# Linear cross-attention followed by an expert-choice mixture-of-experts feed-forward block

A Trainium2 kernel in raw Bass, and a series of changes to it. Each change is traced through the code, then its result is given.

The kernel first forms a key-value product for each of eight batches, then takes 16 tiles of 128 tokens through query normalisation, softmax, attention, projection, a residual and a second normalisation, and finally routes tokens to experts, gathers them, applies the expert layers and scatters the result back by an accumulating DMA. Each engine runs a list of stages through `steps`: at step i a stage with lag l handles tile i - l, first unrolled, then in a `Fori` of two steps per trip, then unrolled again. Most per-tile buffers have two halves chosen by tile parity `p`, and `r` counts the earlier tiles of that half. The eight PSUM banks are shared out by role, for example `W` for the projection and `X` for the transposed rows and router logits. Order between engines comes only from semaphores, whose counts are mostly written as functions of the batch, tile or expert index.

## The inputs

The reference program's inputs, by name, type and shape:

~~~text
x: float32 [8, 256, 256]
ctx_1024: float32 [8, 120, 256]
L0_xattn_Wq: float32 [256, 512]
L0_xattn_Wkv: float32 [256, 1024]
L0_xattn_null_kv: float32 [2, 64]
L0_xattn_ln_q_g: float32 [512]
L0_xattn_ln_q_b: float32 [512]
L0_xattn_ln_out_g: float32 [512]
L0_xattn_ln_out_b: float32 [512]
L0_xattn_Wout: float32 [512, 256]
L0_ffn_norm_weight: float32 [256]
L0_ffn_router_w: float32 [8, 256]
L0_ffn_router_b: float32 [8]
L0_ffn_fc1_w: float32 [8, 1024, 256]
L0_ffn_fc1_b: float32 [8, 1024]
L0_ffn_fc2_w: float32 [8, 256, 1024]
L0_ffn_fc2_b: float32 [8, 256]
~~~

## The kernel

This version passes the check below. Parts that the changes do not touch are left out, as marked.

~~~python
from contextlib import ExitStack
import concourse.bass as bass
from concourse import mybir
ALU = mybir.AluOpType
ACT = mybir.ActivationFunctionType
AX = mybir.AxisListType
F32 = mybir.dt.float32
F32R = mybir.dt.float32r
BF16 = mybir.dt.bfloat16
I32 = mybir.dt.int32
U32 = mybir.dt.uint32
P = 128
EPS = 1e-5
TOP_BIT = 30
FAR = 999.0
def steps(eng, n, stages, between=None):
    lag = max(l for l, _ in stages)
    head = lag + 2
    pairs = (n - max(0, *(-l for l, _ in stages)) - head) // 2
    def step(i):
        for l, stage in stages:
            if 0 <= i - l < n:
                stage(i - l, (i - l) % 2, (i - l) // 2)
    for i in range(head):
        step(i)
    if between:
        between()
    if pairs > 1:
        with eng.Fori(0, pairs) as j:
            for h in range(2):
                for l, stage in stages:
                    first = head + h - l
                    stage(2 * j + first, first % 2, j + first // 2)
    else:
        pairs = 0
    for i in range(head + 2 * pairs, n + lag):
        step(i)
def at_least(eng, sem, value):
    if isinstance(value, int) and value <= 0:
        return
    eng.wait_ge(sem, value)
def wait_apart(eng, sem, value, passes):
    at_least(eng, sem, value)
    if not isinstance(value, int):
        eng.sem_inc(passes)
def xattn_experts(nc, a, out, xn_dram):
    NB, NX, H = 8, 256, 256
    M = a["ctxT"].shape[-1]
    M1 = M + 1
    INNER = a["wq"].shape[-1]
    HEADS, HD = 8, INNER // 8
    C = INNER // P
    KH = H // P
    T = NB * NX
    NT = T // P
    E = a["w1T"].shape[0]
    FF = a["w1T"].shape[-1]
    FC = FF // P
    CAP = T // E
    CS = CAP // P
    ET = E * NT
    assert ET == P and CS == 2
    ctx = ExitStack()
    with ctx:
        def sb(name, shape, dt=F32):
            return ctx.enter_context(nc.sbuf_tensor(name, shape, dt))
        attention = ExitStack()
        def sba(name, shape, dt=F32):
            return attention.enter_context(nc.sbuf_tensor(name, shape, dt))
        def pb(name):
            return ctx.enter_context(nc.psum_tensor(name, [P, 512], F32))
        def sem(name):
            return ctx.enter_context(nc.semaphore(name))
        def sem2(name):
            return [sem(name + "_even"), sem(name + "_odd")]
        const = sb("const", [P, 5, P])
# ... lines 77 to 97 left out
        nm1 = sb("nm1", [P, 2, 1])
        x1 = sb("x1", [P, 2, H])
        xn = sb("xn", [P, 2, H])
        logit = sb("logit", [P, E, NT])
        lmax = sb("lmax", [P, NT])
        lsum = sb("lsum", [P, NT])
        lrec = sb("lrec", [P, NT])
        prob = sb("prob", [P, E, NT])
        probT = sb("probT", [P, P])
        hits = sb("hits", [P, 3, P], BF16)
# ... lines 108 to 118 left out
        slot = sb("slot", [P, P])
        gate = sb("gate", [P, E, NT])
        gsum = sb("gsum", [P, NT])
        grec = sb("grec", [P, NT])
        gres = sb("gres", [P, ET])
        list5 = sb("list5", [P, ET, 5], BF16)
        ghm = sb("ghm", [P, 2, CS])
        ge = sb("ge", [P, 2, CS])
        fields = sb("fields", [P, NT, 5], BF16)
        listed = sb("listed", [P, 2, CS, 5])
        idx = sb("idx", [P, 2, CS], I32)
# ... lines 130 to 176 left out
        attention.close()
        onehot = sb("onehot", [P, NT, CAP], BF16)
        xe = sb("xe", [P, 2, CS, H])
        xeT_hi = sb("xeT_hi", [P, KH, CAP], F32R)
# ... lines 181 to 193 left out
        s_const = sem("s_const")
        s_ctx = sem2("s_ctx")
        s_k = sem("s_k")
        s_v = sem("s_v")
# ... lines 198 to 204 left out
        s_kv = sem("s_kv")
        s_x = sem2("s_x")
        s_xr = sem2("s_xr")
        s_eps = sem("s_eps")
        s_sq = sem("s_sq")
        s_var = sem("s_var")
        s_q = sem("s_q")
        s_rq = sem("s_rq")
        s_u = sem("s_u")
        s_zb = sem("s_zb")
        s_qmax = sem("s_qmax")
        s_qe = sem("s_qe")
        s_qrec = sem("s_qrec")
        s_qT = sem("s_qT")
        s_qTs = sem("s_qTs")
        s_o = sem("s_o")
        s_os = sem("s_os")
        s_ostat = sem("s_ostat")
        s_ro = sem("s_ro")
        s_oT = sem("s_oT")
        s_oTs = sem("s_oTs")
        s_w = sem("s_w")
        s_xb = sem("s_xb")
        s_x1 = sem("s_x1")
        s_x1stat = sem("s_x1stat")
        s_r1 = sem("s_r1")
        s_xn = sem("s_xn")
        s_xst = sem2("s_xst")
        s_xnT = sem("s_xnT")
        s_xnTs = sem("s_xnTs")
        s_lg = sem("s_lg")
        s_logit = sem("s_logit")
        s_sm = sem("s_sm")
        s_lexp = sem("s_lexp")
        s_pT = sem("s_pT")
        s_bit = sem("s_bit")
        s_cnt = sem("s_cnt")
        s_mT = sem("s_mT")
        s_rank = sem("s_rank")
        s_sel = sem("s_sel")
        s_oh = sem("s_oh")
        s_il = sem("s_il")
        s_idx = sem("s_idx")
        s_xe = sem2("s_xe")
        s_xeT = sem("s_xeT")
        s_xes = sem("s_xes")
        s_w1 = sem("s_w1")
        s_w2 = sem("s_w2")
        s_w1h = sem("s_w1h")
        s_w2h = sem("s_w2h")
# ... lines 255 to 262 left out
        s_ys = sem("s_ys")
        s_sc = sem2("s_sc")
        s_pass_dve, s_pass_pool, s_pass_sp = sem("s_pass_dve"), sem("s_pass_pool"), sem("s_pass_sp")
        G = FC // 2
        def quarter(w, p, j):
            w = w[:] if p is None else w[:, p]
            rows, cols = w.shape[1], w.shape[2]
            if rows == KH:
                return w[:, j // 2, (j % 2) * (cols // 2):(j % 2 + 1) * (cols // 2)]
            return w[:, 2 * j:2 * j + 2, :]
        def bcast(ap, n):
            return ap.rearrange("(a n) -> a n", a=1).to_broadcast([P, n])
        PREP_BIAS = 1 + C
        PREP_GAIN = PREP_BIAS + 3 * KH + 1 + C
        PREP_DONE = PREP_GAIN + 1 + C + KH
        CONSTS = 9
        SM_PROB = 5
        ROUNDS = TOP_BIT // 2
        masks = bank[4][:, :].bitcast(BF16)
        SEL_RANKS, SEL_DONE = 2, 14
        def bit_counted(k):
            return 2 + 6 * k + 3
        BIT_MASKS = bit_counted(ROUNDS - 1) + 5
# ... lines 286 to 293 left out
        def _(sp):
            def ctx_load(b, p, r):
                wait_apart(sp, s_v, b - 1, s_pass_sp)
                sp.dma_start(cT[:, p], a["ctxT"][b]).then_inc(s_ctx[p], 16)
            def w_load(e, p, r):
                wait_apart(sp, s_w1l, 4 * e, s_pass_sp)
                sp.dma_start(w1[:], a["w1T"][e]).then_inc(s_w1, 16)
                wait_apart(sp, s_w2l, 4 * e, s_pass_sp)
                sp.dma_start(w2[:], a["w2T"][e]).then_inc(s_w2, 16)
            def x_load(t, p, r):
                wait_apart(sp, s_eps, 3 * (t - 1), s_pass_sp)
                wait_apart(sp, s_q, t - 1, s_pass_sp)
                sp.dma_start(xT[:, p], a["xT"][r][:, :, p * P:(p + 1) * P]).then_inc(s_x[p], 16)
                sp.dma_start(xs[:, p], a["x"][r][p * P:(p + 1) * P, :]).then_inc(s_x[p], 16)
            ctx_load(0, 0, 0)
            for dst, src in early:
                sp.dma_start(dst, src).then_inc(s_in, 16)
            for p in range(2):
                sp.dma_start(vs[M:M1, p, :], a["nullv"]).then_inc(s_null, 16)
            ctx_load(1, 1, 0)
            for dst, src in middle:
                sp.dma_start(dst, src).then_inc(s_mid, 16)
            for t in range(2):
                x_load(t, t, 0)
            for dst, src in late:
                sp.dma_start(dst, src).then_inc(s_late, 16)
            w_load(0, 0, 0)
            steps(sp, NB - 2, [(0, lambda b, p, r: ctx_load(b + 2, p, r + 1))])
            def xr_load(t, p, r):
                wait_apart(sp, s_x1, t - 1, s_pass_sp)
                sp.dma_start(xr[:, p], a["x"][r][p * P:(p + 1) * P, :]).then_inc(s_xr[p], 16)
            def x_store(t, p, r):
                sp.wait_ge(s_x1, t + 1)
                sp.dma_start(out[r][p * P:(p + 1) * P, :], x1[:, p]).then_inc(s_xst[p], 16)
                sp.wait_ge(s_xn, t + 1)
                sp.dma_start(xn_dram[r][p * P:(p + 1) * P, :], xn[:, p]).then_inc(s_xst[p], 16)
            steps(sp, NT, [(0, lambda t, p, r: None if isinstance(t, int) and t < 2 else x_load(t, p, r)),
                           (3, xr_load), (6, x_store)])
            steps(sp, E - 1, [(0, lambda e, p, r: w_load(e + 1, 1 - p, r + p))])
        @block.tensor
        def _(pe):
            K, V, TK, CKV = bank[0], bank[1], bank[2], bank[3]
            mean_q, mean_o, bias_o = bank[4], bank[5], bank[6]
            def k_and_v(b, p, r):
                pe.wait_ge(s_ctx[p], 16 * (r + 1))
                at_least(pe, s_kexp, b)
                for c in range(C):
                    for k in range(KH):
                        mm = pe.matmul(K[:, c * M:(c + 1) * M], wk[:, k, c * P:(c + 1) * P], cT[:, p, k, :],
                                       start=(k == 0), stop=(k == KH - 1))
                mm.then_inc(s_k, 1)
                at_least(pe, s_vs, b)
                for k in range(KH):
                    mm = pe.matmul(V[0:M, :], cT[:, p, k, :], wv[:, k, :], start=(k == 0), stop=(k == KH - 1))
                mm.then_inc(s_v, 1)
            def k_turn(b, p, r):
                pe.wait_ge(s_kexp, b + 1)
                at_least(pe, s_keTs, b)
                for c in range(C):
                    mm = pe.transpose(TK[0:M1, c * P:(c + 1) * P], kexp[:, p, c, :], ident)
                mm.then_inc(s_keT, 1)
            def k_times_v(b, p, r):
                pe.wait_ge(s_keTs, b + 1)
                pe.wait_ge(s_vs, b + 1)
                at_least(pe, s_kv, b)
                for c in range(C):
                    mm = pe.matmul(CKV[:, c * P:(c + 1) * P], keT[:, c * P:(c + 1) * P],
                                   vs[:, p, c * P:(c + 1) * P], start=True, stop=True)
                mm.then_inc(s_ctxkv, 1)
# ... lines 363 to 376 left out
            pe.wait_ge(s_null, 32)
            steps(pe, NB, [(1, k_turn), (0, k_and_v), (1, k_times_v)], weight_means)
            Q, O = bank[0:2], bank[2:4]
            TQ, TO, W, X = bank[4:8]
            def queries(t, p, r):
                pe.wait_ge(s_x[p], 32 * (r + 1))
                at_least(pe, s_u, t - 1)
                for k in range(KH):
                    mm = pe.matmul(Q[p][:, :], xT[:, p, k, :], wq[:, k, :], start=(k == 0), stop=(k == KH - 1))
                mm.then_inc(s_q, 1)
            def q_turn(t, p, r):
                pe.wait_ge(s_qe, t + 1)
                at_least(pe, s_qTs, t)
                for c in range(C):
                    mm = pe.transpose(TQ[:, c * P:(c + 1) * P], zq[:, p, c * P:(c + 1) * P], ident)
                mm.then_inc(s_qT, 1)
            def attend(t, p, r):
                pe.wait_ge(s_qTs, t + 1)
                if isinstance(t, int) and t < 2:
                    pe.wait_ge(s_kv, NB)
                at_least(pe, s_os, t - 1)
                for c in range(C):
                    mm = pe.matmul(O[p][:, c * P:(c + 1) * P], qT[:, c * P:(c + 1) * P], kv[:, r, c, :],
                                   start=True, stop=True)
                mm.then_inc(s_o, 1)
            def o_turn(t, p, r):
                pe.wait_ge(s_os, t + 1)
                at_least(pe, s_oTs, t)
                for c in range(C):
                    mm = pe.transpose(TO[:, c * P:(c + 1) * P], os_[:, p, c * P:(c + 1) * P], ident)
                mm.then_inc(s_oT, 1)
            def project(t, p, r):
                pe.wait_ge(s_oTs, t + 1)
                at_least(pe, s_x1, t)
                for c in range(C):
                    mm = pe.matmul(W[:, 0:H], oT[:, c * P:(c + 1) * P], wo[:, c, :],
                                   start=(c == 0), stop=(c == C - 1))
                mm.then_inc(s_w, 1)
            def xn_turn(t, p, r):
                pe.wait_ge(s_xn, t + 1)
                at_least(pe, s_logit, t)
                for k in range(KH):
                    mm = pe.transpose(X[:, k * P:(k + 1) * P], xn[:, p, k * P:(k + 1) * P], ident)
                mm.then_inc(s_xnT, 1)
            def route(t, p, r):
                pe.wait_ge(s_xnTs, t + 1)
                for k in range(KH):
                    mm = pe.matmul(X[:, H:H + E], xnT[:, k * P:(k + 1) * P], rw[:, k, :],
                                   start=(k == 0), stop=(k == KH - 1))
                mm.then_inc(s_lg, 1)
            pe.wait_ge(s_kexp, NB)
            pe.wait_ge(s_vs, NB)
            pe.wait_ge(s_prep, PREP_DONE)
            steps(pe, NT, [(5, xn_turn), (2, q_turn), (3, o_turn), (0, queries), (2, attend), (3, project),
                           (5, route)])
            SEL = bank[0]
            pe.wait_ge(s_sm, SM_PROB)
            pe.transpose(SEL[:, 0:P], prob[:].rearrange("p e t -> p (e t)"), ident).then_inc(s_pT, 1)
            for k in range(ROUNDS):
                pe.wait_ge(s_bit, bit_counted(k))
                pe.matmul(bank[1][:, 0:4], groupb, count[:], start=True, stop=True).then_inc(s_cnt, 1)
            pe.wait_ge(s_bit, BIT_MASKS)
            for m in range(2):
                mm = pe.transpose(masks[:, m * P:(m + 1) * P], mask[:, m, :], identb)
            mm.then_inc(s_mT, 1)
            pe.wait_ge(s_sel, SEL_RANKS)
            pe.matmul(bank[2][:, 0:P], upperb, maskT[:, 0, :], start=True, stop=False)
            pe.matmul(bank[2][:, 0:P], rowsb[:, 0, :], beforeb, start=False, stop=True).then_inc(s_rank, 1)
            pe.matmul(bank[3][:, 0:P], upperb, maskT[:, 1, :], start=True, stop=False)
            pe.matmul(bank[3][:, 0:P], rowsb[:, 1, :], beforeb, start=False, stop=False)
            pe.matmul(bank[3][:, 0:P], rowsb[:, 0, :], groupb, start=False, stop=True).then_inc(s_rank, 1)
            LIST, XE = bank[0], bank[1]
            HB, Y = bank[2:6], bank[6:8]
            def lists(e, p, r):
                pe.wait_ge(s_oh, (NT + 1) * (e + 1))
                at_least(pe, s_idx, 4 * e)
                for s in range(CS):
                    for t in range(NT):
                        mm = pe.matmul(LIST[:, 5 * s:5 * s + 5], onehot[:, t, s * P:(s + 1) * P],
                                       fields[:, t, :],
                                       start=(t == 0), stop=(t == NT - 1))
                mm.then_inc(s_il, 1)
            def xe_turn(e, p, r):
                pe.wait_ge(s_xe[p], 32 * (r + 1))
                at_least(pe, s_xes, 2 * KH * e)
                for s in range(CS):
                    for k in range(KH):
                        mm = pe.transpose(XE[:, k * CAP + s * P:k * CAP + (s + 1) * P],
                                          xe[:, p, s, k * P:(k + 1) * P], ident)
                mm.then_inc(s_xeT, 1)
# ... lines 467 to 493 left out
            pe.wait_ge(s_sel, SEL_DONE)
            steps(pe, E, [(0, lists), (1, first), (1, lambda e, p, r: second(0, e, p)), (0, xe_turn),
                          (1, lambda e, p, r: second(1, e, p))])
        @block.vector
        def _(dve):
            K, CKV = bank[0], bank[3]
# ... lines 500 to 535 left out
            def k_max(b, p, r):
                dve.wait_ge(s_k, b + 1)
                at_least(dve, s_kexp, b - 1)
                dve.tensor_reduce(nkmax0[:, p, :], K[:, 0:C * M].rearrange("q (c m) -> q c m", c=C), AX.X,
                                  ALU.max, negate=True).then_inc(s_kneg, 1)
                dve.wait_ge(s_kneg, 3 * b + 1)
                dve.tensor_tensor(nkmax[:, p, :], nkmax0[:, p, :], nnullk[:], ALU.min).then_inc(s_kneg, 1)
                dve.wait_ge(s_kneg, 3 * b + 2)
                dve.tensor_tensor(nulld[:, p, :], nkmax[:, p, :], nullk[:], ALU.add).then_inc(s_kneg, 1)
            def kv_scale(b, p, r):
                if isinstance(b, int) and b == 0:
                    dve.wait_ge(s_const, CONSTS)
                dve.wait_ge(s_kexp, b + 1)
                dve.tensor_tensor(ksum[:, p, :], ksum[:, p, :], kexp[:, p, :, M], ALU.add).then_inc(s_ksum, 1)
                dve.wait_ge(s_ksum, 2 * b + 1)
                dve.reciprocal(krec[:, p, :], ksum[:, p, :]).then_inc(s_ksum, 1)
                dve.wait_ge(s_ksum, 2 * b + 2)
                dve.wait_ge(s_ctxkv, b + 1)
                for h in range(2):
                    part = slice(h * HD, (h + 1) * HD)
                    ins = dve.scalar_tensor_tensor(
                        out=kv[part, b, :, part],
                        in0=CKV[part, :].rearrange("q (c d) -> q c d", c=C)[:, :, part], scalar=8.0,
                        in1=krec[part, p, :].unsqueeze(2).to_broadcast([HD, C, HD]),
                        op0=ALU.mult, op1=ALU.mult)
                ins.then_inc(s_kv, 1)
            steps(dve, NB, [(0, k_max), (1, kv_scale)], weights)
            Q, O = bank[0:2], bank[2:4]
            W, X = bank[6:8]
            heads = "q (h d) -> q h d"
            def x_stats(t, p, r):
                dve.wait_ge(s_x[p], 32 * (r + 1))
                dve.bn_stats(statx[:, p, :], xs[:, p, :]).then_inc(s_eps, 1)
                wait_apart(dve, s_eps, 3 * t + 1, s_pass_dve)
                dve.bn_aggr(mvx[:, p, :], statx[:, p, :]).then_inc(s_eps, 1)
                dve.wait_ge(s_eps, 3 * t + 2)
                dve.tensor_scalar(epsx[:, p, :], mvx[:, p, 1:2], EPS, EPS, ALU.add, ALU.mult).then_inc(s_eps, 1)
            def q_var(t, p, r):
                dve.wait_ge(s_sq, t + 1)
                dve.wait_ge(s_eps, 3 * t + 3)
                at_least(dve, s_rq, t - 1)
                dve.scalar_tensor_tensor(out=varq[:, p, :], in0=sumsq[:, p, :], scalar=1.0 / INNER,
                                         in1=epsx[:, p, :], op0=ALU.mult, op1=ALU.add).then_inc(s_var, 1)
            def q_norm(t, p, r):
                dve.wait_ge(s_rq, t + 1)
                at_least(dve, s_qT, t - 1)
                dve.scalar_tensor_tensor(out=zq[:, p, :], in0=Q[p][:, :], scalar=rq[:, p, :], in1=gq[:],
                                         op0=ALU.mult, op1=ALU.mult).then_inc(s_u, 1)
            def q_max(t, p, r):
                dve.wait_ge(s_zb, t + 1)
                at_least(dve, s_qe, t - 1)
                dve.tensor_reduce(nqmax[:, p, :], zq[:, p, :].rearrange(heads, d=HD), AX.X, ALU.max, negate=True)\
                   .then_inc(s_qmax, 1)
            def q_rec(t, p, r):
                dve.wait_ge(s_qe, t + 1)
                dve.reciprocal(qrec[:, p, :], qsum[:, p, :]).then_inc(s_qrec, 1)
            def o_scale(t, p, r):
                dve.wait_ge(s_o, t + 1)
                dve.wait_ge(s_qrec, t + 1)
                at_least(dve, s_oT, t - 1)
                at_least(dve, s_ro, t - 1)
                dve.tensor_tensor(os_[:, p, :].rearrange(heads, d=HD), O[p][:, :].rearrange(heads, d=HD),
                                  qrec[:, p, :].unsqueeze(2).to_broadcast([P, HEADS, HD]), ALU.mult)\
                   .then_inc(s_os, 1)
                dve.wait_ge(s_os, t + 1)
                dve.bn_stats(stato[:, p, :], os_[:, p, :]).then_inc(s_ostat, 1)
                wait_apart(dve, s_ostat, 3 * t + 1, s_pass_dve)
                dve.bn_aggr(mvo[:, p, :], stato[:, p, :]).then_inc(s_ostat, 1)
                dve.wait_ge(s_ostat, 3 * t + 2)
                dve.tensor_scalar(varo[:, p, :], mvo[:, p, 1:2], EPS, None, ALU.add).then_inc(s_ostat, 1)
            def residual(t, p, r):
                dve.wait_ge(s_w, t + 1)
                dve.wait_ge(s_ro, t + 1)
                dve.wait_ge(s_xb, t + 1)
                at_least(dve, s_r1, 2 * (t - 1))
                at_least(dve, s_xn, t - 1)
                at_least(dve, s_xst[p], 32 * r)
                dve.scalar_tensor_tensor(out=x1[:, p, :], in0=W[:, 0:H], scalar=ro[:, p, :], in1=xr[:, p, :],
                                         op0=ALU.mult, op1=ALU.add).then_inc(s_x1, 1)
                dve.wait_ge(s_x1, t + 1)
                dve.bn_stats(stat1[:, p, :], x1[:, p, :]).then_inc(s_x1stat, 1)
                wait_apart(dve, s_x1stat, 3 * t + 1, s_pass_dve)
                dve.bn_aggr(mv1[:, p, :], stat1[:, p, :]).then_inc(s_x1stat, 1)
                dve.wait_ge(s_x1stat, 3 * t + 2)
                dve.tensor_scalar(var1[:, p, :], mv1[:, p, 1:2], 1.0 + EPS, EPS * EPS, ALU.mult, ALU.add)\
                   .then_inc(s_x1stat, 1)
            def take_logits(t, p, r):
                dve.wait_ge(s_lg, t + 1)
                dve.tensor_tensor(logit[:, :, t], X[:, H:H + E],
                                  rb[:], ALU.add).then_inc(s_logit, 1)
            dve.wait_ge(s_late, 16 * len(late))
            dve.wait_ge(s_prep, PREP_DONE)
            steps(dve, NT, [(1, q_norm), (4, residual), (1, q_max), (0, x_stats), (0, q_var), (2, q_rec),
                            (2, o_scale), (5, take_logits)])
            by_tile = "q e t -> q t e"
            dve.wait_ge(s_logit, NT)
            dve.tensor_reduce(lmax[:], logit[:].rearrange(by_tile), AX.X, ALU.max).then_inc(s_sm, 1)
            dve.wait_ge(s_sm, 1)
            dve.tensor_tensor(logit[:], logit[:], lmax[:].unsqueeze(1).to_broadcast([P, E, NT]), ALU.subtract)\
               .then_inc(s_sm, 1)
            dve.wait_ge(s_lexp, 1)
            dve.tensor_reduce(lsum[:], prob[:].rearrange(by_tile), AX.X, ALU.add).then_inc(s_sm, 1)
            dve.wait_ge(s_sm, 3)
            dve.reciprocal(lrec[:], lsum[:]).then_inc(s_sm, 1)
            dve.wait_ge(s_sm, 4)
            dve.tensor_tensor(prob[:], prob[:], lrec[:].unsqueeze(1).to_broadcast([P, E, NT]), ALU.mult)\
               .then_inc(s_sm, 1)
            dve.wait_ge(s_pT, 1)
            dve.tensor_copy(probT[:], bank[0][:, 0:P]).then_inc(s_bit, 1)
            dve.tensor_copy(trial[:, 0, :], more[:, 0, :]).then_inc(s_bit, 1)
            for k in range(ROUNDS):
                now, nxt = trial[:, k % 2, :], trial[:, (k + 1) % 2, :]
                dve.wait_ge(s_bit, bit_counted(k) - 3)
                with nc.allow_low_precision("counts up to 128 are exact in bfloat16"):
                    for j in range(1, 4):
                        dve.tensor_scalar(hits[:, j - 1, :], probT[:], now[:, j:j + 1].bitcast(F32), 0.0, ALU.is_ge,
# ... lines 652 to 682 left out
            def one_hots(e, tiles):
                at_least(dve, s_il, e)
                for t in tiles:
                    dve.tensor_scalar(onehot[:, t, :], slotsb[:], slot[:, bass.ds(e * NT + t, 1)], None,
                                      ALU.is_equal).then_inc(s_oh, 1)
            def take_fields(e, p, r):
                at_least(dve, s_il, e)
                dve.tensor_copy(fields[:], list5[:, bass.ds(e * NT, NT), :]).then_inc(s_oh, 1)
            flat = gate[:].rearrange("q e t -> q (e t)")
            dve.scalar_tensor_tensor(out=flat, in0=slot[:], scalar=CAP - 0.5,
# ... lines 693 to 704 left out
            dve.wait_ge(s_sel, 9)
            dve.tensor_tensor(gate[:], gate[:], grec[:].unsqueeze(1).to_broadcast([P, E, NT]), ALU.mult)\
               .then_inc(s_sel, 1)
            one_hots(0, range(8, 10))
# ... lines 709 to 719 left out
            LIST, XE, Y = bank[0], bank[1], bank[6:8]
            def take_lists(e, p, r):
                dve.wait_ge(s_il, e + 1)
                at_least(dve, s_sc[p], 32 * r)
                dve.tensor_copy(listed[:, p, :, :], LIST[:, 0:5 * CS].rearrange("q (s f) -> q s f", f=5))\
                   .then_inc(s_idx, 1)
                dve.wait_ge(s_idx, 4 * e + 1)
                dve.tensor_tensor(idx[:, p, :], listed[:, p, :, 0], listed[:, p, :, 1], ALU.add).then_inc(s_idx, 1)
                dve.tensor_tensor(ghm[:, p, :], listed[:, p, :, 2], listed[:, p, :, 3], ALU.add).then_inc(s_idx, 1)
                dve.wait_ge(s_idx, 4 * e + 3)
                dve.tensor_tensor(ge[:, p, :], ghm[:, p, :], listed[:, p, :, 4], ALU.add).then_inc(s_idx, 1)
            def split_xe(e, p, r):
                dve.wait_ge(s_xeT, e + 1)
                at_least(dve, s_h, G * e)
                for k in range(KH):
                    dve.tensor_scalar(xeT_hi[:, k, :], XE[:, k * CAP:(k + 1) * CAP], nw[:, k:k + 1], None,
                                      ALU.mult).then_inc(s_xes, 1)
                for k in range(KH):
                    dve.wait_ge(s_xes, 2 * KH * e + k + 1)
                    dve.scalar_tensor_tensor(out=xeT_lo[:, k, :], in0=XE[:, k * CAP:(k + 1) * CAP],
                                             scalar=nw[:, k:k + 1], in1=xeT_hi[:, k, :].bitcast(F32),
                                             op0=ALU.mult, op1=ALU.subtract).then_inc(s_xes, 1)
            def split_hm(e, g):
                dve.wait_ge(s_hmh, G * e + g + 1)
                dve.tensor_tensor(hm_lo[:, 2 * g:2 * g + 2, :], hm[:, 2 * g:2 * g + 2, :],
                                  hm_hi[:, 2 * g:2 * g + 2, :].bitcast(F32), ALU.subtract).then_inc(s_hml, 1)
            def w1_low(e, p, r):
                if isinstance(e, int) and e < 2:
                    return
                for j in range(4):
                    dve.wait_ge(s_w1h, 4 * e + j + 1)
                    dve.tensor_tensor(quarter(w1_lo, p, j), quarter(w1, None, j),
                                      quarter(w1_hi, p, j).bitcast(F32), ALU.subtract).then_inc(s_w1l, 1)
            def add_bias(s, e, p):
                dve.wait_ge(s_y, CS * e + s + 1)
                if s == 0:
                    at_least(dve, s_ys, CS * (e - 1))
                dve.tensor_tensor(yb[:, p, s, :], Y[s][:, 0:H], b2[:, e, :], ALU.add).then_inc(s_yb, 1)
            stages = [(0, take_lists)]
            for g in range(G):
                stages += [(1, lambda e, p, r, g=g: split_hm(e, g)),
                           (-1, lambda e, p, r, g=g: one_hots(e, range(2 * g, 2 * g + 2)))]
            stages += [(1, lambda e, p, r: add_bias(0, e, p)), (-1, lambda e, p, r: one_hots(e, range(2 * G, NT))),
                       (-1, take_fields), (0, split_xe), (1, lambda e, p, r: add_bias(1, e, p)), (-1, w1_low)]
            dve.wait_ge(s_sel, SEL_DONE)
            take_fields(0, 0, 0)
            steps(dve, E, stages)
        @block.scalar
        def _(act):
            K, V, TK = bank[0], bank[1], bank[2]
            def k_exp(b, p, r):
                act.wait_ge(s_kneg, 3 * (b + 1))
                at_least(act, s_keT, b - 1)
                at_least(act, s_ksum, 2 * (b - 1))
                for c in range(C):
                    act.activation(kexp[:, p, c, 0:M], K[:, c * M:(c + 1) * M], ACT.Exp,
                                   bias=nkmax[:, p, c:c + 1], accum_out=ksum[:, p, c:c + 1])
                act.activation(kexp[:, p, :, M], nulld[:, p, :], ACT.Exp).then_inc(s_kexp, 1)
            def v_copy(b, p, r):
                act.wait_ge(s_v, b + 1)
                at_least(act, s_ctxkv, b - 1)
                act.activation(vs[0:M, p, :], V[0:M, :], ACT.Copy).then_inc(s_vs, 1)
            def keT_copy(b, p, r):
                act.wait_ge(s_keT, b + 1)
                at_least(act, s_ctxkv, b)
                act.activation(keT[:], TK[0:M1, :], ACT.Copy).then_inc(s_keTs, 1)
            act.wait_ge(s_null, 32)
            steps(act, NB, [(1, keT_copy), (0, k_exp), (0, v_copy)])
            Q = bank[0:2]
            TQ, TO, W, X = bank[4:8]
            def q_squares(t, p, r):
                act.wait_ge(s_q, t + 1)
                at_least(act, s_var, t - 1)
                act.activation(squares[:, p, :], Q[p][:, :], ACT.Square, accum_out=sumsq[:, p, :]).then_inc(s_sq, 1)
            def q_exp(t, p, r):
                act.wait_ge(s_qmax, t + 1)
                at_least(act, s_qrec, t - 1)
                for h in range(HEADS):
                    part = zq[:, p, h * HD:(h + 1) * HD]
                    ins = act.activation(part, part, ACT.Exp, bias=nqmax[:, p, h:h + 1],
                                         accum_out=qsum[:, p, h:h + 1])
                ins.then_inc(s_qe, 1)
            def qT_copy(t, p, r):
                act.wait_ge(s_qT, t + 1)
                at_least(act, s_o, t)
                act.activation(qT[:], TQ[:, :], ACT.Copy).then_inc(s_qTs, 1)
            def oT_copy(t, p, r):
                act.wait_ge(s_oT, t + 1)
                at_least(act, s_w, t)
                act.activation(oT[:], TO[:, :], ACT.Copy).then_inc(s_oTs, 1)
            def xn_scale(t, p, r):
                act.wait_ge(s_r1, 2 * (t + 1))
                act.wait_ge(s_x1, t + 1)
                at_least(act, s_xnT, t - 1)
                at_least(act, s_xst[p], 32 * r)
                act.activation(xn[:, p, :], x1[:, p, :], ACT.Identity, bias=nm1[:, p, :], scale=r1[:, p, :]).then_inc(s_xn, 1)
            def xnT_copy(t, p, r):
                act.wait_ge(s_xnT, t + 1)
                at_least(act, s_lg, t)
                act.activation(xnT[:], X[:, 0:H], ACT.Copy).then_inc(s_xnTs, 1)
            steps(act, NT, [(5, xnT_copy), (2, qT_copy), (3, oT_copy), (4, xn_scale), (0, q_squares),
                            (1, q_exp)])
            act.wait_ge(s_sm, 2)
            act.activation(prob[:], logit[:], ACT.Exp).then_inc(s_lexp, 1)
            def w1_high(e, p, r):
                for j in range(4):
                    if j == 0:
                        act.wait_ge(s_w1, 16 * (e + 1))
                        at_least(act, s_h, G * (e - 1))
                    act.activation(quarter(w1_hi, p, j), quarter(w1, None, j), ACT.Copy).then_inc(s_w1h, 1)
            def w2_high(e, p, r):
                for j in range(4):
                    if j == 0:
                        act.wait_ge(s_w2, 16 * (e + 1))
                        at_least(act, s_y, CS * (e - 1))
                    act.activation(quarter(w2_hi, p, j), quarter(w2, None, j), ACT.Copy).then_inc(s_w2h, 1)
            for e in range(2):
                w1_high(e, e, 0)
                w2_high(e, e, 0)
            HB = bank[2:6]
            def gelu(e, g):
                act.wait_ge(s_h, G * e + g + 1)
                at_least(act, s_hml, G * (e - 1) + g + 1)
                for f in range(2 * g, 2 * g + 2):
                    ins = act.activation(hm[:, f, :], HB[g % 4][:, (f % 2) * CAP:(f % 2 + 1) * CAP], ACT.Gelu,
                                         bias=b1[:, bass.ds(e, 1), f])
                ins.then_inc(s_hm, 1)
            def hm_high(e, g):
                act.wait_ge(s_hm, G * e + g + 1)
                if g == 0:
                    at_least(act, s_y, CS * e)
                act.activation(hm_hi[:, 2 * g:2 * g + 2, :], hm[:, 2 * g:2 * g + 2, :], ACT.Copy)\
                   .then_inc(s_hmh, 1)
            def weigh(e, p, r):
                for s in range(CS):
                    act.wait_ge(s_yb, CS * e + s + 1)
                    if s == 0:
                        at_least(act, s_sc[p], 32 * r)
                    act.activation(ys[:, p, s, :], yb[:, p, s, :], ACT.Copy, scale=ge[:, p, s:s + 1])\
                       .then_inc(s_ys, 1)
            def later(split):
                return lambda e, p, r: None if isinstance(e, int) and e < 2 else split(e, p, r)
# ... lines 862 to 864 left out
            stages += [(1, lambda e, p, r: hm_high(e, G - 1)), (0, later(w2_high)), (-1, later(w1_high)), (1, weigh)]
            steps(act, E, stages)
        @block.gpsimd
        def _(pool):
# ... lines 869 to 876 left out
            pool.tensor_copy(list5[:, :, 0:2], tokid[:]).then_inc(s_const, 1)
            def q_root(t, p, r):
                pool.wait_ge(s_var, t + 1)
                at_least(pool, s_u, t - 1)
                pool.tensor_tensor(rq[:, p, :], varq[:, p, :], mhalf[:, 0:1], ALU.pow).then_inc(s_rq, 1)
            def q_bias(t, p, r):
                pool.wait_ge(s_u, t + 1)
                pool.tensor_tensor(zq[:, p, :], zq[:, p, :], bq[:], ALU.add).then_inc(s_zb, 1)
            def o_root(t, p, r):
                pool.wait_ge(s_ostat, 3 * (t + 1))
                at_least(pool, s_x1, t - 1)
                pool.tensor_tensor(ro[:, p, :], varo[:, p, :], mhalf[:, 0:1], ALU.pow).then_inc(s_ro, 1)
            def x_bias(t, p, r):
                pool.wait_ge(s_xr[p], 16 * (r + 1))
                pool.tensor_tensor(xr[:, p, :], xr[:, p, :], bout[:], ALU.add).then_inc(s_xb, 1)
            def x1_root(t, p, r):
                pool.wait_ge(s_x1stat, 3 * (t + 1))
                at_least(pool, s_xn, t - 1)
                pool.tensor_tensor(r1[:, p, :], var1[:, p, :], mhalf[:, 0:1], ALU.pow).then_inc(s_r1, 1)
                wait_apart(pool, s_r1, 2 * t + 1, s_pass_pool)
                pool.tensor_scalar(nm1[:, p, :], mv1[:, p, 0:1], r1[:, p, :], -1.0, ALU.mult, ALU.mult)\
                    .then_inc(s_r1, 1)
            pool.wait_ge(s_late, 16 * len(late))
            pool.wait_ge(s_const, CONSTS)
            pool.wait_ge(s_prep, PREP_DONE)
            steps(pool, NT, [(1, q_bias), (4, x1_root), (3, x_bias), (0, q_root), (2, o_root)])
            xn_rows = xn_dram.rearrange("b n h -> (b n) h")
            out_rows = out.rearrange("b n h -> (b n) h")
            def gather(e, p, r):
                at_least(pool, s_xeT, e - 1)
                wait_apart(pool, s_idx, 4 * (e + 1), s_pass_pool)
                for s in range(CS):
                    pool.indirect_dma_start(
                        xe[:, p, s, :], None, xn_rows,
                        bass.IndirectOffsetOnAxis(ap=idx[:, p, s:s + 1].bitcast(U32), axis=0)).then_inc(s_xe[p], 16)
            def scatter(e, p, r):
                if p == 0:
                    at_least(pool, s_sc[1], 32 * r)
                else:
                    pool.wait_ge(s_sc[0], 32 * (r + 1))
                wait_apart(pool, s_ys, CS * (e + 1), s_pass_pool)
                for s in range(CS):
                    pool.indirect_dma_start(
                        out_rows, bass.IndirectOffsetOnAxis(ap=idx[:, p, s:s + 1].bitcast(U32), axis=0),
                        ys[:, p, s, :], None, compute_op=ALU.add).then_inc(s_sc[p], 16)
            def w1_low(e, p, j):
                pool.wait_ge(s_w1h, 4 * e + j + 1)
                pool.tensor_tensor(quarter(w1_lo, p, j), quarter(w1, None, j), quarter(w1_hi, p, j).bitcast(F32),
                                   ALU.subtract).then_inc(s_w1l, 1)
            def w2_low(e, p, r):
                for j in range(4):
                    pool.wait_ge(s_w2h, 4 * e + j + 1)
                    pool.tensor_tensor(quarter(w2_lo, p, j), quarter(w2, None, j),
                                       quarter(w2_hi, p, j).bitcast(F32), ALU.subtract).then_inc(s_w2l, 1)
            for e in range(2):
                for j in range(4):
                    w1_low(e, e, j)
                w2_low(e, e, 0)
            for p in range(2):
                pool.wait_ge(s_xst[p], 32 * (NT // 2))
            steps(pool, E, [(2, scatter), (0, gather),
                            (0, lambda e, p, r: None if isinstance(e, int) and e < 2 else w2_low(e, p, r))])
            for p in range(2):
                pool.wait_ge(s_sc[p], 32 * (E // 2))
def build(nc, args, out):
    xn_dram = nc.dram_tensor("xn_rows", (8, 256, 256), F32, kind="Internal").ap()
    xattn_experts(nc, args, out, xn_dram)
def kernel(**inputs):
    import numpy as _np
    import concourse.bacc as _bacc
    from concourse import mybir as _mybir
    from concourse.bass_utils import run_bass_kernel_spmd as _run
    i = {k: _np.asarray(v) for k, v in inputs.items()}
    part = _np.arange(128)
    tile_of, expert_of = part % 16, part // 16
    same = expert_of[:, None] == expert_of[None, :]
    const = _np.stack([_np.eye(128), part[:, None] < part[None, :], same,
                       same & (tile_of[:, None] < tile_of[None, :]), _np.full((128, 128), 1 / 256)], 1)
    tokid = _np.stack([_np.broadcast_to(part[:, None], (128, 128)),
                       _np.broadcast_to(128 * tile_of[None, :], (128, 128))], 2)
    more = _np.array([[j << (28 - 2 * k) for j in range(4)] for k in range(15)], _np.int32).reshape(-1)
    wkv = i["L0_xattn_Wkv"]
    def rows(w):
        return w.reshape(-1, 128, w.shape[-1]).transpose(1, 0, 2)
    named = {
# ... lines 962 to 967 left out
        "nullk": _np.tile(i["L0_xattn_null_kv"][0], 2)[:, None].repeat(4, 1),
        "nullv": _np.tile(i["L0_xattn_null_kv"][1], 8)[None, :],
# ... lines 970 to 988 left out
    for name, value in named.items():
        value = _np.ascontiguousarray(value)
        arrays[f"in_{name}_dram"] = value
        args[name] = nc.dram_tensor(f"in_{name}_dram", value.shape, _mybir.dt.from_np(value.dtype),
                                    kind="ExternalInput").ap()
    out = nc.dram_tensor("out_0_dram", (8, 256, 256), F32, kind="ExternalOutput").ap()
# ... lines 995 to 998 left out
~~~

## The check

Each version is built for the chip and then run in the instruction-level simulator with its race detector on. The run must end, and the outputs must be finite and agree with the reference within bounds. A version can fail by a data race (a PSUM bank conflict among them), a semaphore race, a deadlock, NaN or inf, wrong values, a read of memory that it has not written, or a refusal by the build. The simulator fills memory that was never written with NaN and refuses most reads of bytes that still belong to an earlier tile.

## Change 1, to the kernel above

~~~diff
--- before.py
+++ after.py
@@ -322,13 +322,14 @@
             def xr_load(t, p, r):
                 wait_apart(sp, s_x1, t - 1, s_pass_sp)
                 sp.dma_start(xr[:, p], a["x"][r][p * P:(p + 1) * P, :]).then_inc(s_xr[p], 16)
-            def x_store(t, p, r):
-                sp.wait_ge(s_x1, t + 1)
+            def x1_store(t, p, r):
+                wait_apart(sp, s_x1, t + 1, s_pass_sp)
                 sp.dma_start(out[r][p * P:(p + 1) * P, :], x1[:, p]).then_inc(s_xst[p], 16)
-                sp.wait_ge(s_xn, t + 1)
+            def xn_store(t, p, r):
+                wait_apart(sp, s_xn, t + 1, s_pass_sp)
                 sp.dma_start(xn_dram[r][p * P:(p + 1) * P, :], xn[:, p]).then_inc(s_xst[p], 16)
             steps(sp, NT, [(0, lambda t, p, r: None if isinstance(t, int) and t < 2 else x_load(t, p, r)),
-                           (3, xr_load), (6, x_store)])
+                           (5, xr_load), (7, x1_store), (8, xn_store)])
             steps(sp, E - 1, [(0, lambda e, p, r: w_load(e + 1, 1 - p, r + p))])
         @block.tensor
         def _(pe):
@@ -427,8 +428,8 @@
             pe.wait_ge(s_kexp, NB)
             pe.wait_ge(s_vs, NB)
             pe.wait_ge(s_prep, PREP_DONE)
-            steps(pe, NT, [(5, xn_turn), (2, q_turn), (3, o_turn), (0, queries), (2, attend), (3, project),
-                           (5, route)])
+            steps(pe, NT, [(4, o_turn), (0, queries), (7, xn_turn), (3, attend), (2, q_turn), (7, route),
+                           (4, project)])
             SEL = bank[0]
             pe.wait_ge(s_sm, SM_PROB)
             pe.transpose(SEL[:, 0:P], prob[:].rearrange("p e t -> p (e t)"), ident).then_inc(s_pT, 1)
@@ -625,8 +626,8 @@
                                   rb[:], ALU.add).then_inc(s_logit, 1)
             dve.wait_ge(s_late, 16 * len(late))
             dve.wait_ge(s_prep, PREP_DONE)
-            steps(dve, NT, [(1, q_norm), (4, residual), (1, q_max), (0, x_stats), (0, q_var), (2, q_rec),
-                            (2, o_scale), (5, take_logits)])
+            steps(dve, NT, [(1, q_norm), (5, residual), (0, x_stats), (1, q_max), (2, q_rec), (3, o_scale),
+                            (0, q_var), (7, take_logits)])
             by_tile = "q e t -> q t e"
             dve.wait_ge(s_logit, NT)
             dve.tensor_reduce(lmax[:], logit[:].rearrange(by_tile), AX.X, ALU.max).then_inc(s_sm, 1)
@@ -817,8 +818,8 @@
                 act.wait_ge(s_xnT, t + 1)
                 at_least(act, s_lg, t)
                 act.activation(xnT[:], X[:, 0:H], ACT.Copy).then_inc(s_xnTs, 1)
-            steps(act, NT, [(5, xnT_copy), (2, qT_copy), (3, oT_copy), (4, xn_scale), (0, q_squares),
-                            (1, q_exp)])
+            steps(act, NT, [(2, q_exp), (4, oT_copy), (7, xnT_copy), (0, q_squares), (6, xn_scale),
+                            (2, qT_copy)])
             act.wait_ge(s_sm, 2)
             act.activation(prob[:], logit[:], ACT.Exp).then_inc(s_lexp, 1)
             def w1_high(e, p, r):
@@ -899,7 +900,7 @@
             pool.wait_ge(s_late, 16 * len(late))
             pool.wait_ge(s_const, CONSTS)
             pool.wait_ge(s_prep, PREP_DONE)
-            steps(pool, NT, [(1, q_bias), (4, x1_root), (3, x_bias), (0, q_root), (2, o_root)])
+            steps(pool, NT, [(1, q_bias), (5, x1_root), (4, x_bias), (0, q_root), (3, o_root)])
             xn_rows = xn_dram.rearrange("b n h -> (b n) h")
             out_rows = out.rearrange("b n h -> (b n) h")
             def gather(e, p, r):
~~~

The change gives the per-tile attention stages new lags on all five engines and new orders on PE, DVE and ACT, and divides `x_store` into `x1_store` and `xn_store`, each with its own lag. Two things are to be checked: whether every wait in the new stage orders is met by work that does not itself sit behind that wait, and whether `s_xst[p]` reaches `32 * r` only once both earlier stores have landed.

`steps` runs each stage at step i on tile i minus its lag. SP's stores apart, DVE's `q_norm` (tile i-1) and `residual` (i-5) need only step i-1 or older: `x_bias` and `project` of i-5 ran at step i-1, `o_root` at i-2. PE's `o_turn`, `queries`, `xn_turn`, `attend` and ACT's `q_exp` need no other engine's step i except SP's load. Then `q_bias` and `x1_root` follow `q_norm` and `residual`, `q_max` follows `q_bias`, `q_rec` follows `q_exp`, `xn_scale` uses the `x1_root` of step i-1, and `oT_copy`, `xnT_copy`, `q_squares` follow their PE stages; `q_turn`, `route`, `project`, `o_scale`, `q_var` follow those, and `qT_copy`, `take_logits`, `q_root`, `o_root` end the step. SP's step i+1 awaits nothing newer than step i-1, so `xr_load` of i-4 and `xn_store` of i-7 arrive. No wait sits in front of the work that meets it.

Each earlier tile of a half adds 16 + 16 to `s_xst[p]`, and r such tiles precede tile t. `x1_store` of t awaits `s_x1` at t + 1, posted by `residual` of t itself, so at that `residual` 32r means every earlier store landed. `xn_scale` of t awaits the same `s_x1`.

Verdict: it passes the check.

Result: the version passed the check.

## Change 2, on top of change 1

~~~diff
--- before.py
+++ after.py
@@ -322,14 +322,13 @@
             def xr_load(t, p, r):
                 wait_apart(sp, s_x1, t - 1, s_pass_sp)
                 sp.dma_start(xr[:, p], a["x"][r][p * P:(p + 1) * P, :]).then_inc(s_xr[p], 16)
-            def x1_store(t, p, r):
-                wait_apart(sp, s_x1, t + 1, s_pass_sp)
+            def x_store(t, p, r):
+                sp.wait_ge(s_x1, t + 1)
                 sp.dma_start(out[r][p * P:(p + 1) * P, :], x1[:, p]).then_inc(s_xst[p], 16)
-            def xn_store(t, p, r):
-                wait_apart(sp, s_xn, t + 1, s_pass_sp)
+                sp.wait_ge(s_xn, t + 1)
                 sp.dma_start(xn_dram[r][p * P:(p + 1) * P, :], xn[:, p]).then_inc(s_xst[p], 16)
             steps(sp, NT, [(0, lambda t, p, r: None if isinstance(t, int) and t < 2 else x_load(t, p, r)),
-                           (5, xr_load), (7, x1_store), (8, xn_store)])
+                           (3, xr_load), (6, x_store)])
             steps(sp, E - 1, [(0, lambda e, p, r: w_load(e + 1, 1 - p, r + p))])
         @block.tensor
         def _(pe):
~~~

The change merges `x1_store` and `xn_store` into one `x_store` with plain waits at lag 6 and puts `xr_load` at lag 3, leaving the other engines' stages alone. Two things are to be checked: whether the waits on `s_x1` and `s_xn` can be met without a load queued behind them on SP, and whether `xr_load` overwrites `xr` only after `residual` has read it.

SP's step i runs `x_load` (tile i), `xr_load` (i-3) and `x_store` (i-6). `x_store` needs `residual` of i-6, at DVE step i-1, and `xn_scale` of i-6, at ACT step i. Ahead of that `xn_scale` on ACT stand `q_exp`, `oT_copy`, `xnT_copy` and `q_squares`; the newest load they rest on is `x_load` of i, which is ahead of `x_store` on SP. The loads behind, `x_load` of i+1 and `xr_load` of i-2, first serve later steps. In front, `xr_load` of i-3 needs `residual` of i-5 at DVE step i, which rests on `x_store` of i-7 and, through `x_bias`, on `xr_load` of i-5, both from earlier SP steps. No circle forms.

`xr_load` on tile t waits for `s_x1` at t-1. `residual` adds one per tile, on the very instruction that reads `xr[:, p]`, so this count covers tiles 0 to t-2, and t-2 is the previous user of the half. `x_bias` of t-2 rewrote that half in place before it, through `s_xb`. The half is free when the load is issued.

Verdict: it passes the check.

Result: the version passed the check.

## Change 3, to the kernel above

~~~diff
--- before.py
+++ after.py
@@ -899,7 +899,7 @@
             pool.wait_ge(s_late, 16 * len(late))
             pool.wait_ge(s_const, CONSTS)
             pool.wait_ge(s_prep, PREP_DONE)
-            steps(pool, NT, [(1, q_bias), (4, x1_root), (3, x_bias), (0, q_root), (2, o_root)])
+            steps(pool, NT, [(1, q_bias), (5, x1_root), (4, x_bias), (0, q_root), (3, o_root)])
             xn_rows = xn_dram.rearrange("b n h -> (b n) h")
             out_rows = out.rearrange("b n h -> (b n) h")
             def gather(e, p, r):
~~~

The change raises the lags of `x1_root`, `x_bias` and `o_root` by one step each on the Pool engine, keeping their order. Two things are to be checked: whether `s_xb` and `s_ro` reach the counts `residual` awaits without work queued behind `residual`, and whether `s_r1` reaches the count `xn_scale` awaits without work queued behind `xn_scale`.

Pool's step i runs `q_bias` (tile i-1), `x1_root` (i-5), `x_bias` (i-4), `q_root` (i) and `o_root` (i-3), while DVE's `residual` at step i takes tile i-4. Its `x_bias` is in Pool step i, behind `q_bias`, which needs only the `q_norm` that DVE runs before `residual`, and `x1_root` of i-5, which needs the previous `residual`. Its `o_root` is in Pool step i-1. Both `s_xb` and `s_ro` reach their counts, and `residual` on tile 0 runs at step 4.

ACT's `xn_scale` has lag 4 and stands directly before `q_squares`. At step 4 it takes tile 0 and waits for `s_r1` at 2. Both additions come from `x1_root` on tile 0, which Pool now reaches at step 5. Before that, `q_root` on tile 4 in Pool step 4 waits for `s_var` at 5, with four given. `q_var` on tile 4 waits on DVE for `s_sq` at 5, also with four given. The fifth comes from `q_squares` on tile 4, behind `xn_scale` on ACT. ACT waits for Pool, Pool for DVE and DVE for ACT.

Verdict: it deadlocks.

Result: the version deadlocked.

~~~text
DeadlockException: Deadlock detected!
simulate(): machine quiescent with 9 timeline(s) still parked — deadlock:
  Core 0: ACT waits for PL, PL waits for DVE, DVE waits for ACT.
  The program has branches, so an instruction said to be still to come may never run.
  Core 0: ACT is stuck at I-3634 (EventSemaphore, just before kernel.py:815): s_r1 (Sem145) is 0 and must be >= 2. PL I-4338 (TensorTensor, kernel.py:895) would add 1, but comes 4 instructions after I-4331, where PL is stuck; 19 more instructions would add to it.
  Core 0: PL is stuck at I-4331 (EventSemaphore, just before kernel.py:881): s_var (Sem125) is 4 and must be >= 5. DVE I-2228 (TensorScalarPtr, kernel.py:577) would add 1, but comes 1 instruction after I-2227, where DVE is stuck; 5 more instructions would add to it.
[cut]
~~~

## Change 4, on top of change 1

~~~diff
--- before.py
+++ after.py
@@ -323,10 +323,10 @@
                 wait_apart(sp, s_x1, t - 1, s_pass_sp)
                 sp.dma_start(xr[:, p], a["x"][r][p * P:(p + 1) * P, :]).then_inc(s_xr[p], 16)
             def x1_store(t, p, r):
-                wait_apart(sp, s_x1, t + 1, s_pass_sp)
+                sp.wait_ge(s_x1, t + 1)
                 sp.dma_start(out[r][p * P:(p + 1) * P, :], x1[:, p]).then_inc(s_xst[p], 16)
             def xn_store(t, p, r):
-                wait_apart(sp, s_xn, t + 1, s_pass_sp)
+                sp.wait_ge(s_xn, t + 1)
                 sp.dma_start(xn_dram[r][p * P:(p + 1) * P, :], xn[:, p]).then_inc(s_xst[p], 16)
             steps(sp, NT, [(0, lambda t, p, r: None if isinstance(t, int) and t < 2 else x_load(t, p, r)),
                            (5, xr_load), (7, x1_store), (8, xn_store)])
@@ -421,6 +421,7 @@
                 mm.then_inc(s_xnT, 1)
             def route(t, p, r):
                 pe.wait_ge(s_xnTs, t + 1)
+                at_least(pe, s_logit, t)
                 for k in range(KH):
                     mm = pe.matmul(X[:, H:H + E], xnT[:, k * P:(k + 1) * P], rw[:, k, :],
                                    start=(k == 0), stop=(k == KH - 1))
@@ -428,7 +429,7 @@
             pe.wait_ge(s_kexp, NB)
             pe.wait_ge(s_vs, NB)
             pe.wait_ge(s_prep, PREP_DONE)
-            steps(pe, NT, [(4, o_turn), (0, queries), (7, xn_turn), (3, attend), (2, q_turn), (7, route),
+            steps(pe, NT, [(4, o_turn), (7, xn_turn), (0, queries), (3, attend), (2, q_turn), (7, route),
                            (4, project)])
             SEL = bank[0]
             pe.wait_ge(s_sm, SM_PROB)
~~~

The change uses plain `wait_ge` in `x1_store` and `xn_store`, adds a wait on `s_logit` to `route`, and places `xn_turn` before `queries` on the tensor engine. Two things are to be checked: whether `xn_turn` and `route` can meet their waits without work queued behind them, and whether the plain waits order each store after the write of its `x1` or `xn` half inside the loop.

PE's step i runs `o_turn` (tile i-4), `xn_turn` (i-7), `queries` (i), `attend`, `q_turn`, `route` (i-7) and `project`. `xn_turn` needs `xn_scale` of i-7, at ACT step i-1, and `s_logit` at i-7, given by `take_logits` of i-8 at DVE step i-1. Both rest on `queries` no newer than i-1, so `queries` of i behind it withholds nothing. `route` needs `xnT_copy` of i-7, which on ACT follows `q_exp` and `oT_copy`; the latter needs `o_turn`, first on PE. Its added `s_logit` count equals the one `xn_turn` already passed.

`residual` adds one to `s_x1` per tile and `xn_scale` one to `s_xn`, each on the writing instruction. `wait_apart` is the same wait, followed inside the loop by `eng.sem_inc(passes)`, so the plain `wait_ge` keeps its place before `dma_start`. The Trainium skill's page "DMA: Bandwidth & Descriptors" states that such waits happen on the issuing sequencer before dispatch. With head 10, the loop's first `x1_store` handles tile 2j+3 and waits for 2j+4; `xn_store` handles 2j+2 and waits for 2j+3.

Verdict: it passes the check.

Result: the version passed the check.
